# A change to a kernel

A Trainium2 kernel in Tile. Each change is traced through the code before it is run; then its result is given, and at the end why.

## The kernel

This version passes the check below. Parts that the changes do not touch are left out, as marked.

~~~python
from contextlib import ExitStack
import numpy as np
import concourse.bass as bass
import concourse.tile as tile
from concourse import bass_isa, mybir
from concourse._compat import with_exitstack
from concourse.masks import make_identity
FP = mybir.dt.float32
BF = mybir.dt.bfloat16
I32 = mybir.dt.int32
AF = mybir.ActivationFunctionType
ALU = mybir.AluOpType
AX = mybir.AxisListType
PSUM = bass.MemoryType.PSUM
DRAM = bass.MemoryType.DRAM
P = 128
D = 128
DE = 64
H = 8
EPS = 1e-5
SLOPE = 0.2
NB = 7
# ... lines 23 to 28 stand in the diff
PR = P // R
SH = 7
class Plan:
    def __init__(self, n, e, nb, groups):
        self.n, self.e, self.nb, self.groups = n, e, nb, groups
        cut = [-(-groups * p // NP) // SG * SG for p in range(NP)] + [groups]
        self.parts = list(zip(cut[:-1], cut[1:]))
        self.tiles, self.lo, self.fill = [], [], []
        for g0, g1 in self.parts:
            tiles, lo, fill = [], [], []
            for b in range(nb):
                mean = (min(e, g1 * GT * P) - g0 * GT * P) * max(0, min(P, n - b * P)) / n / R
                t = -(-int(np.ceil((mean + 4.5 * mean**0.5) / PR)) // 4) * 4
                f = min(t * PR // P, -(-int(t * PR - mean + 4.9 * mean**0.5) // P))
                tiles.append(t)
                fill.append(f)
                lo.append(t * PR - f * P)
            self.tiles.append(tiles)
            self.fill.append(fill)
            self.lo.append(lo)
        self.cap = [max(t) * PR for t in self.tiles]
        self.trash = GT * P // R
        self.rows = [nb * c + self.trash for c in self.cap]
        self.win = [
            int(np.clip(round((g + 0.5) * GT * P * n / e) - P // 2, 0, nb * P - P))
            for g in range(groups)
        ]
    def bounds(self):
        out = []
        for p in range(NP):
            first = np.arange(self.nb + 1) * self.cap[p]
            lo = first + np.array(self.lo[p] + [0])
            end = first + np.array([t * PR for t in self.tiles[p]] + [self.trash])
            out.append(np.repeat(np.stack([first, lo, end]), R, axis=1))
        return np.array(out, np.float32)
def general(
    ctx, tc, n_edges, x, xT, src, dst, ea, WqT, WkT, WeT, Wv, Wn, A1, A2, bq, bk, be, bv, bn, b1,
    b2, gamma, beta, out,
):
    nc = tc.nc
    nb = x.shape[1]
    rows = P * nb
    T = src.shape[1]
    G = T // GT
    HALF = GT * P // 2
    const = ctx.enter_context(tc.tile_pool(name="gconst", bufs=1))
    dram = ctx.enter_context(tc.tile_pool(name="gdram", bufs=1, space=DRAM))
    tq = dram.tile([rows, D], FP, name="tq")
    tk = dram.tile([rows, D], FP, name="tk")
    tv = dram.tile([rows, D], FP, name="tv")
    acc = [dram.tile([rows + P, D], FP, name=f"acc{r}") for r in range(R)]
    srcI = const.tile([P, T], I32)
    nc.sync.dma_start(out=srcI, in_=src)
    nc.vector.tensor_scalar(srcI, srcI, rows - 1, None, op0=ALU.min)
    dstI = const.tile([P, T], I32)
    nc.sync.dma_start(out=dstI, in_=dst)
    ident = const.tile([P, P], FP)
    make_identity(nc, ident)
    below = const.tile([P, P], FP)
    nc.gpsimd.memset(below, 1.0)
    nc.gpsimd.affine_select(
        out=below, in_=below, compare_op=ALU.is_gt, fill=0.0, base=0,
# ... lines 91 to 93 left out
    nc.gpsimd.iota(spare, pattern=[[0, 1]], base=rows, channel_multiplier=1,
# ... lines 95 to 97 left out
    def row_bcast(ap, n, name):
        t = const.tile([P, n], FP, name=name)
        nc.scalar.dma_start(out=t, in_=ap.to_broadcast([P, n]))
        return t
    b2_b = row_bcast(b2.rearrange("h o -> o h"), H, "b2_b")
    gamma_b = row_bcast(gamma, D, "gamma_b")
    beta_b = row_bcast(beta, D, "beta_b")
    A2s = const.tile([D, H], FP)
    nc.scalar.dma_start(out=A2s, in_=A2)
    We2 = const.tile([P, 2, D], FP)
    with tc.tile_pool(name="gprep", bufs=1) as prep, tc.tile_pool(
        name="gnodes", bufs=3
    ) as nodes, tc.tile_pool(name="gpprep", bufs=1, space=PSUM) as pprep, tc.tile_pool(
        name="gpnode", bufs=4, space=PSUM
    ) as pnode:
        zero = prep.tile([P, (nb + 1) * D], FP)
        nc.gpsimd.memset(zero, 0.0)
        for r in range(R):
            if r == 0:
                nc.scalar.dma_start(out=acc[0][rows:, :], in_=zero[:, :D])
# ... lines 118 to 121 left out
        W, WeS, bias = first_layer(nc, prep, pprep, WqT, WkT, WeT, Wv, Wn, A1, bq, bk, be, bv, bn, b1)
        nc.vector.memset(We2, 0.0)
        nc.vector.tensor_copy(We2[0:DE, 0, :], WeS[0:DE, :])
        nc.vector.tensor_copy(We2[DE:P, 1, :], WeS[DE:P, :])
        Wf = W.rearrange("k s d -> k (s d)")
        for g in range(nb // NB):
# ... lines 128 to 130 left out
            for j in range(NB):
                pn = pnode.tile([P, 4 * D], FP)
                nc.tensor.matmul(pn, xt[:, j, :], Wf, start=True, stop=True)
                nc.vector.tensor_add(
                    ns[:, :, j, :],
                    pn.rearrange("p (s d) -> p s d", s=4),
                    bias,
                )
            for s, t in enumerate((tq, tk, tv, acc[0][:rows, :])):
# ... lines 140 to 146 left out
    nc.vector.tensor_scalar(toSpare, srcF, -1.0, spare, op0=ALU.mult, op1=ALU.add)
    def gather(to, table, idx, t):
        nc.gpsimd.indirect_dma_start(
            out=to, out_offset=None, in_=table[:, :],
            in_offset=bass.IndirectOffsetOnAxis(ap=idx[:, t : t + 1], axis=0),
        )
    S = const.tile([P, T], FP)
    with tc.tile_pool(name="gea", bufs=3) as eap, tc.tile_pool(
        name="ggath", bufs=3
    ) as gp, tc.tile_pool(name="ghid", bufs=4) as hp, tc.tile_pool(
        name="gph", bufs=5, space=PSUM
    ) as php, tc.tile_pool(name="gpsc", bufs=2, space=PSUM) as pscp:
        for c0 in range(0, G, CG):
            ng = min(CG, G - c0)
            nt = ng * GT
            eat = eap.tile([P, CG, HALF], FP)
            nc.sync.dma_start(out=eat[:, :ng, :], in_=ea[:, c0 : c0 + ng, :])
            psc = pscp.tile([P, CG * GT, H], FP)
            for gi in range(ng):
                t0 = (c0 + gi) * GT
                qg = gp.tile([P, GT, D], FP)
                kg = gp.tile([P, GT, D], FP)
                for i in range(GT):
                    gather(qg[:, i, :], tq, srcI, t0 + i)
                    gather(kg[:, i, :], tk, dstI, t0 + i)
                for h in range(2):
                    ph = php.tile([D, HALF], FP)
                    nc.tensor.matmul(ph, We2[:, h, :], eat[:, gi, :], start=True, stop=False)
                    for i in range(GT // 2):
                        for n, t in enumerate((qg, kg)):
                            nc.tensor.matmul(
                                ph[:, i * P : (i + 1) * P], t[:, h * (GT // 2) + i, :], ident,
                                start=False, stop=(i == GT // 2 - 1 and n == 1),
                            )
                    low = hp.tile([D, HALF], FP)
                    nc.scalar.activation(low, ph, AF.Copy, scale=SLOPE)
                    hm = hp.tile([D, HALF], FP)
                    nc.vector.tensor_tensor(hm, ph, low, op=ALU.max)
                    for i in range(GT // 2):
                        nc.tensor.matmul(
                            psc[:, gi * GT + h * (GT // 2) + i, :],
# ... lines 188 to 201 left out
    t0 = n_edges // P
# ... lines 203 to 207 left out
    mx = const.tile([P, 1], FP)
# ... lines 209 to 214 left out
    nc.scalar.activation(S, S, AF.Exp, bias=nmx, scale=1.0 / H, accum_out=sm)
# ... lines 216 to 219 left out
    nc.vector.tensor_scalar(S, S, rs, None, op0=ALU.mult)
    with tc.tile_pool(name="gvg", bufs=3) as vp, tc.tile_pool(
        name="gsel", bufs=2 * GT + 2
    ) as sp, tc.tile_pool(name="gscr", bufs=2) as scrp, tc.tile_pool(
        name="gidx", bufs=3
    ) as ip, tc.tile_pool(name="gso", bufs=3) as op_, tc.tile_pool(
        name="gpT", bufs=4, space=PSUM
    ) as pTp, tc.tile_pool(name="gpo", bufs=4, space=PSUM) as pop:
        def front(g):
            vg = vp.tile([P, GT, D], FP)
            for i in range(GT):
                gather(vg[:, i, :], tv, dstI, g * GT + i)
            cnt = ip.tile([P, GT], FP)
            sels = []
            for q in range(GT // 4):
                pT = pTp.tile([P, 4, P], FP)
                for i in range(4):
                    t = g * GT + q * 4 + i
                    nc.tensor.transpose(
                        pT[:, i, :], srcF[:, t : t + 1].to_broadcast([P, P]), ident
                    )
                for i in range(4):
                    j = q * 4 + i
                    t = g * GT + j
                    sel = sp.tile([P, P], FP)
                    nc.vector.tensor_scalar(
                        sel, pT[:, i, :], srcF[:, t : t + 1], S[:, t : t + 1],
                        op0=ALU.is_equal, op1=ALU.mult,
                    )
                    scr = scrp.tile([P, P], FP)
                    nc.vector.scalar_tensor_tensor(
                        scr, pT[:, i, :], srcF[:, t : t + 1], below,
                        op0=ALU.is_equal, op1=ALU.mult, accum_out=cnt[:, j : j + 1],
                    )
                    sels.append(sel)
            cols = slice(g * GT, (g + 1) * GT)
            mv = ip.tile([P, GT], FP)
            nc.vector.scalar_tensor_tensor(
                mv, cnt, 1.0, toSpare[:, cols], op0=ALU.min, op1=ALU.mult
            )
            idx = ip.tile([P, GT], I32)
            nc.vector.tensor_tensor(idx, mv, srcF[:, cols], op=ALU.add)
            return vg, sels, idx
        def back(g, vg, sels, idx):
            so = op_.tile([P, GT, D], FP)
            for q in range(GT // 4):
                po = pop.tile([P, 4, D], FP)
                for i in range(4):
                    nc.tensor.matmul(
                        po[:, i, :], sels[q * 4 + i], vg[:, q * 4 + i, :], start=True, stop=True
                    )
                nc.scalar.activation(so[:, q * 4 : q * 4 + 4, :], po, AF.Copy)
            for i in range(GT):
                nc.gpsimd.indirect_dma_start(
                    out=acc[i % R][:, :],
                    out_offset=bass.IndirectOffsetOnAxis(ap=idx[:, i : i + 1], axis=0),
                    in_=so[:, i, :], in_offset=None, compute_op=ALU.add,
                )
# ... lines 278 to 284 left out
    with tc.tile_pool(name="gfin", bufs=2) as fp, tc.tile_pool(name="gst", bufs=4) as stp:
        for g in range(nb // NB):
# ... lines 287 to 289 left out
            parts = fp.tile([P, R, NB, D], FP)
# ... lines 291 to 301 left out
def first_layer(nc, prep, pprep, WqT, WkT, WeT, Wv, Wn, A1, bq, bk, be, bv, bn, b1):
# ... lines 303 to 310 left out
    cols = prep.tile([D, 3], FP)
    for i, b in enumerate((bq, bk, be)):
        nc.sync.dma_start(out=cols[:, i : i + 1], in_=b)
    W = prep.tile([D, 4, D], FP)
    nc.sync.dma_start(out=W[:, 2, :], in_=Wv)
    nc.sync.dma_start(out=W[:, 3, :], in_=Wn)
    bias = prep.tile([P, 4, D], FP)
# ... lines 318 to 330 left out
    WeS = prep.tile([P, D], FP)
# ... lines 332 to 340 left out
def two_norms(nc, fp, stp, y, xs, gamma_b, beta_b, eps, out):
    def stats(y):
        mv = stp.tile([P, NB, 2], FP)
        for j in range(NB):
            st = stp.tile([P, 6], FP)
# ... lines 346 to 371 left out
):
    nc = tc.nc
    nb = plan.nb
    T = src.shape[1]
    G = T // GT
    NBK = nb + 1
    EG = GT * P
    const = ctx.enter_context(tc.tile_pool(name="const", bufs=1))
    dram = ctx.enter_context(tc.tile_pool(name="dram", bufs=1, space=DRAM))
    qtab = dram.tile([P, nb, 3 * D], BF, name="qtab")
    kvtab = dram.tile([nb * P, 6 * D], BF, name="kvtab")
    htab = dram.tile([P, nb, D], FP, name="htab")
    atab = [dram.tile([P, nb, D], FP, name=f"atab{p}") for p in range(NP)]
    rtab = [
        [dram.tile([plan.rows[p], WR], FP, name=f"rtab{p}_{r}") for r in range(R)]
        for p in range(NP)
    ]
    dtab = dram.tile([G, EG], BF, name="dtab")
    ident = const.tile([P, P], FP)
    make_identity(nc, ident)
    identB = const.tile([P, P], BF)
    nc.vector.tensor_copy(identB, ident)
    onesF = const.tile([P, P], FP)
    nc.vector.memset(onesF, 1.0)
# ... lines 396 to 398 left out
    iotaP = const.tile([P, 1], FP)
    nc.gpsimd.iota(iotaP, pattern=[[0, 1]], base=0, channel_multiplier=1,
# ... lines 401 to 403 left out
    def row_bcast(ap, n, name):
        t = const.tile([P, n], FP, name=name)
        nc.scalar.dma_start(out=t, in_=ap.to_broadcast([P, n]))
# ... lines 407 to 409 left out
    A2s = const.tile([D, 32], FP)
    nc.vector.memset(A2s, 0.0)
    nc.scalar.dma_start(out=A2s[:, :H], in_=A2)
    b2_c = const.tile([P, 1], FP)
    nc.vector.memset(b2_c, 0.0)
    headsum = const.tile([P, 4], FP)
    nc.vector.memset(headsum, 0.0)
    for j in range(4):
        nc.scalar.dma_start(out=b2_c[32 * j : 32 * j + H, :], in_=b2)
        nc.vector.memset(headsum[32 * j : 32 * j + 32, j : j + 1], 1.0)
    fmax = max(max(f) for f in plan.fill)
    empty = const.tile([P, fmax, WR], FP)
    nc.gpsimd.memset(empty, 0.0)
    nc.vector.memset(empty[:, :, 2 * D : 2 * D + 1], -1e30)
    def fill(p):
        tiles, cap = plan.tiles[p], plan.cap[p]
        full = [b for b in range(nb) if tiles[b] == tiles[0] and plan.fill[p][b] == plan.fill[p][0]]
        sizes = [(0, len(full))] + [(b, 1) for b in range(len(full), nb) if tiles[b]]
        for b, n in sizes:
            rows, f = tiles[b] * PR, plan.fill[p][b]
            for r in range(R):
                nc.scalar.dma_start(
                    out=rtab[p][r][b * cap : (b + n) * cap, :]
                    .rearrange("(b c) w -> b c w", b=n)[:, rows - f * P : rows, :]
                    .rearrange("b (p k) w -> p b (k w)", p=P),
                    in_=empty[:, :f, :]
                    .rearrange("p (o k) w -> p o (k w)", o=1)
                    .to_broadcast([P, n, f * WR]),
                )
    fill(0)
    WeS = const.tile([P, D], FP)
    with tc.tile_pool(name="prep", bufs=1) as prep, tc.tile_pool(
        name="nodes", bufs=2
    ) as nodes, tc.tile_pool(name="pprep", bufs=1, space=PSUM) as pprep, tc.tile_pool(
        name="pnode", bufs=4, space=PSUM
    ) as pnode:
        W, We_, bias = first_layer(
            nc, prep, pprep, WqT, WkT, WeT, Wv, Wn, A1, bq, bk, be, bv, bn, b1
        )
        nc.vector.tensor_copy(WeS, We_)
        Wf = W.rearrange("k s d -> k (s d)")
        for g in range(nb // NB):
# ... lines 452 to 455 left out
            for j in range(NB):
# ... lines 457 to 460 left out
                nc.vector.tensor_add(ns[:, j, :, :], pn, bias)
            sq = nodes.tile([P, NB, 3, D], BF)
            skv = nodes.tile([P, NB, 3, 2, D], BF)
            rest = ns[:, :, 0:3, :]
            for s in range(3):
                nc.scalar.activation(sq[:, :, s, :], rest[:, :, 0, :], AF.Copy)
                nc.scalar.activation(skv[:, :, s, :, :], rest[:, :, 1:3, :], AF.Copy)
# ... lines 468 to 478 left out
            nc.sync.dma_start(
                out=qtab[:, bl, :], in_=sq.rearrange("p b s d -> p b (s d)")
            )
            nc.sync.dma_start(
                out=kvtab.rearrange("(b p) w -> p b w", p=P)[:, bl, :],
                in_=skv.rearrange("p b s t d -> p b (s t d)"),
            )
    bad = const.tile([P, 2 + 2 * NP], FP)
    blk = const.tile([P, T], BF)
    srcl = const.tile([P, T], BF)
    with tc.tile_pool(name="tmp", bufs=2) as tmp:
# ... lines 490 to 493 left out
        for c, (g0, g1) in enumerate(chunks):
            m = g1 - g0
            dI = tmp.tile([CH, EG], I32)
            nc.sync.dma_start(out=dI[:m, :], in_=dst_g[g0:g1, :])
            wn = tmp.tile([CH, 1], FP)
            nc.sync.dma_start(out=wn[:m, :], in_=win[g0:g1, :])
            dl = tmp.tile([CH, EG], BF)
            nc.vector.tensor_scalar(dl[:m, :], dI[:m, :], wn[:m, :], None, op0=ALU.subtract)
            nc.sync.dma_start(out=dtab[g0:g1, :], in_=dl[:m, :])
            nc.vector.tensor_reduce(mm[:m, 0, c : c + 1], dl[:m, :], AX.X, ALU.max)
            nc.vector.tensor_reduce(mm[:m, 1, c : c + 1], dl[:m, :], AX.X, ALU.min)
            ts = slice(g0 * GT, g1 * GT)
            sI = tmp.tile([P, CH * GT], I32)
            nc.sync.dma_start(out=sI[:, : m * GT], in_=src[:, ts])
            bI = tmp.tile([P, CH * GT], I32)
            nc.vector.tensor_scalar(
                bI[:, : m * GT], sI[:, : m * GT], SH, None, op0=ALU.logical_shift_right
            )
            nc.vector.tensor_copy(blk[:, ts], bI[:, : m * GT])
            nc.vector.scalar_tensor_tensor(
                srcl[:, ts], bI[:, : m * GT], -float(P), sI[:, : m * GT],
                op0=ALU.mult, op1=ALU.add,
            )
        lim = const.tile([P, 2], FP)
        nc.vector.tensor_reduce(lim[:, 0:1], mm[:, 0, :], AX.X, ALU.max)
        nc.vector.tensor_reduce(lim[:, 1:2], mm[:, 1, :], AX.X, ALU.min)
        nc.vector.tensor_scalar(bad[:, 0:1], lim[:, 0:1], -(P - 1.0), None, op0=ALU.add)
        nc.vector.tensor_scalar(bad[:, 1:2], lim[:, 1:2], -1.0, None, op0=ALU.mult)
    above = const.tile([P, P], BF)
    nc.gpsimd.memset(above, 1.0)
    nc.gpsimd.affine_select(
        out=above, in_=above, compare_op=ALU.is_gt, fill=0.0, base=0,
        pattern=[[1, P]], channel_multiplier=-1,
    )
    onesB = const.tile([P, P], BF)
    nc.vector.memset(onesB, 1.0)
    blkno = const.tile([P, NBK, GT], BF)
    nc.vector.tensor_copy(
        blkno, iotaF[:, :NBK].rearrange("p (b o) -> p b o", o=1).to_broadcast([P, NBK, GT])
    )
    twin = const.tile([P, GT], FP)
    nc.vector.memset(twin, 0.0)
# ... lines 536 to 551 stand in the diff
    srow = pool("srow", 3, space=DRAM)
    php = pool("ph", 2, space=PSUM)
    pscp = pool("psc", 1, space=PSUM)
    psmp = pool("psm", 1, space=PSUM)
    paccp = pool("pacc", 1, space=PSUM)
    def make(p):
        g0, g1 = plan.parts[p]
# ... lines 559 to 659 stand in the diff
                out=lim, in_=bounds[p, i + 1 : i + 2, :].to_broadcast([P, NBK * R])
            )
            nc.vector.tensor_tensor(
                lim, lim if i == 0 else runf, runf if i == 0 else lim, op=ALU.subtract
            )
            nc.vector.tensor_reduce(bad[:, 2 + 2 * p + i : 3 + 2 * p + i], lim, AX.X, ALU.max)
    units = [(p, b) for p in range(NP) for b in range(nb) if plan.tiles[p][b]]
    NU = NP * nb
    top = const.tile([1, NU + 1], FP)
    nc.vector.memset(top[:, 0:1], -3e38)
    ref = const.tile([P, NU], FP)
    nc.vector.memset(ref, 3e38)
    sums = const.tile([P, NU], FP)
    nc.vector.memset(sums, 0.0)
# ... lines 674 to 850 stand in the diff
        nc.vector.memset(none, 0.0)
        for p, b in skipped:
            nc.sync.dma_start(out=atab[p][:, b, :], in_=none)
    pm = psmp.tile([P, 4 * P], FP, name="psm")
    nc.tensor.matmul(
        pm[:, 0:1], onesF[0:1, :], top[:, last[0] : last[0] + 1], start=True, stop=True
    )
    nm = const.tile([P, 1], FP, name="nmL")
    nc.vector.tensor_scalar(nm, pm[:, 0:1], -1.0 / H, None, op0=ALU.mult)
    fac = const.tile([P, NU], FP)
    nc.scalar.activation(fac, ref, AF.Exp, bias=nm, scale=-1.0)
    zz = const.tile([P, NU], FP)
    nc.vector.tensor_mul(zz, sums, fac)
    zp = const.tile([P, 1], FP)
    nc.vector.tensor_reduce(zp, zz, AX.X, ALU.add)
    nc.tensor.matmul(pm[:, 1:2], onesF, zp, start=True, stop=True)
    rs = const.tile([P, 1], FP)
    nc.vector.reciprocal(rs, pm[:, 1:2])
    nc.vector.tensor_scalar(fac, fac, rs, None, op0=ALU.mult)
    bd = const.tile([P, 1], FP)
    nc.vector.tensor_reduce(bd, bad, AX.X, ALU.max)
    nc.tensor.matmul(pm[0:1, P : 2 * P], bd, ident, start=True, stop=True)
    b1x = const.tile([1, 1], FP)
    nc.vector.tensor_reduce(b1x, pm[0:1, P : 2 * P], AX.X, ALU.max)
    nc.vector.tensor_scalar(flag, b1x, 0.0, None, op0=ALU.is_gt)
    work.close()
    fp = pool("fin", 2)
    stp = pool("st", 4)
    for g in range(nb // NB):
        bl = slice(g * NB, (g + 1) * NB)
        xs = fp.tile([P, NB, D], FP)
        nc.sync.dma_start(out=xs, in_=x[:, bl, :])
        hs = fp.tile([P, NB, D], FP)
        nc.sync.dma_start(out=hs, in_=htab[:, bl, :])
        parts = fp.tile([P, NP, NB, D], FP)
        for p in range(NP):
            nc.sync.dma_start(out=parts[:, p, :, :], in_=atab[p][:, bl, :])
        y = hs
        for p in range(NP):
            for j in range(NB):
                u = p * nb + g * NB + j
                nc.vector.scalar_tensor_tensor(
                    y[:, j, :], parts[:, p, j, :], fac[:, u : u + 1], y[:, j, :],
                    op0=ALU.mult, op1=ALU.add,
                )
        two_norms(nc, fp, stp, y, xs, gamma_b, beta_b, eps, out[:, bl, :])
def kernel_body(tc, n, n_edges, x, xT, src, dst, dst_g, win, bounds, *rest):
    nc = tc.nc
    plan = Plan(n, n_edges, x.shape[1], src.shape[1] // GT)
    with tc.tile_pool(name="flag", bufs=1) as fpool:
        flag = fpool.tile([1, 1], I32)
        with ExitStack() as ctx:
            sorted_path(ctx, tc, plan, flag, x, xT, src, dst, dst_g, win, bounds, *rest)
# ... lines 904 to 907 left out
def kernel(**inputs):
    import concourse.bacc as bacc
    from concourse.bass_utils import run_bass_kernel_spmd as run
# ... lines 911 to 913 left out
    nb = -(-n // (P * NB)) * NB
    groups = -(-e // (P * GT))
    ep = groups * GT * P
    plan = Plan(n, e, nb, groups)
    def padded(v, rows, fill=0):
        o = np.full((rows, *v.shape[1:]), fill, v.dtype)
        o[: v.shape[0]] = v
        return o
    x = padded(a["x"], P * nb).reshape(nb, P, d)
    dst = padded(a["dst"], ep, n - 1)
    ins = {
        "x": x.transpose(1, 0, 2),
        "xT": x.transpose(2, 0, 1),
        "src": padded(a["src"], ep, nb * P).reshape(-1, P).T,
        "dst": dst.reshape(-1, P).T,
        "dst_g": dst.reshape(groups, GT * P),
        "win": np.array(plan.win, np.float32)[:, None],
        "bounds": plan.bounds(),
        "ea": padded(a["edge_attr_64"], ep)
        .reshape(groups, 2, GT * P // 2, DE)
        .transpose(1, 3, 0, 2)
        .reshape(2 * DE, groups, GT * P // 2),
# ... lines 936 to 945 left out
    arrays, args = {}, []
    for name, v in ins.items():
        v = np.ascontiguousarray(v)
        arrays[f"in_{name}"] = v
        args.append(
# ... lines 951 to 954 left out
    out = nc.dram_tensor("out_0", (P, nb, d), FP, kind="ExternalOutput").ap()
    with tile.TileContext(nc) as tc:
        kernel_body(tc, n, e, *args, out)
    r = run(nc, [arrays], core_ids=[0])
    return r.results[0]["out_0"].transpose(1, 0, 2).reshape(P * nb, d)[:n]
~~~

## The check

Each version is built for the chip and then run in the instruction-level simulator with its race detector on. The run must end, and the outputs must be finite and agree with the reference within bounds. A version can fail by a data race, a semaphore race, a deadlock, NaN or inf, wrong values, a read of memory that it has not written, or a refusal by the build. The simulator fills memory that was never written with NaN and refuses most reads of bytes that still belong to an earlier tile. Tile gives a tile its slot at its first write; tiles of one tag take their slots in the order in which the code first writes them, while other ready work may be reordered; a deadlock over slots is found when the kernel is built.

## Change 1, to the kernel above

~~~diff
--- before.py
+++ after.py
@@ -23,6 +23,8 @@
 GT = 8
 CG = 4
 SG = 1
+AHEAD = 5
+BLKS = 4
 NP = 2
 R = 4
 WR = 260
@@ -536,16 +538,18 @@
     work = ctx.enter_context(ExitStack())
     pool = lambda name, bufs, **k: work.enter_context(tc.tile_pool(name=name, bufs=bufs, **k))
     one = pool("one", 1)
-    eap = pool("ea", 2)
+    eap = pool("ea", 3)
     wp = pool("win", 3)
     lp = pool("plc", 2)
     rp = pool("rec", 3)
     pkvp = pool("pkv", 1, space=PSUM)
     pcp = pool("pcn", 1, space=PSUM)
-    bp = pool("blk", 4)
-    qp = pool("qs", 3)
+    bp = pool("blk", BLKS)
+    qp = pool("qs", BLKS)
+    slp = pool("sl", 5)
     rowp = pool("row", 2)
     hp = pool("hid", 5)
+    op_ = pool("oht", 2)
     zp_ = pool("z", 2)
     scp = pool("sc", 3)
     selp = pool("sel", 2)
@@ -559,101 +563,135 @@
         run = one.tile([P, NBK, R], FP)
         runf = run.rearrange("p b r -> p (b r)")
         nc.sync.dma_start(out=runf, in_=bounds[p, 0:1, :].to_broadcast([P, NBK * R]))
-        eat = dstb = None
-        def places(g):
-            bg = blk[:, g * GT : (g + 1) * GT]
+        data, ohds, ohs, ats, idxs, recs = {}, {}, {}, {}, {}, {}
+        def load(g):
+            if g >= g1:
+                return
+            eat = eap.tile([P, EG // 2], FP)
+            nc.sync.dma_start(out=eat, in_=ea[:, g, :])
+            dstb = eap.tile([P, EG], BF)
+            nc.sync.dma_start(out=dstb, in_=dtab[g : g + 1, :].to_broadcast([P, EG]))
+            kvw = wp.tile([P, 3, 2 * D], BF)
+            nc.sync.dma_start(
+                out=kvw.rearrange("p s w -> p (s w)"),
+                in_=kvtab[plan.win[g] : plan.win[g] + P, :],
+            )
+            data[g] = eat, dstb, kvw
+        def onehots(g):
+            if g >= g1:
+                return
+            ohd = wp.tile([P, EG], BF)
+            nc.vector.tensor_scalar(ohd, data[g][1], iotaP, None, op0=ALU.is_equal)
             oh = lp.tile([P, NBK, GT], BF)
             nc.vector.tensor_tensor(
-                oh, bg.rearrange("p (o t) -> p o t", o=1).to_broadcast([P, NBK, GT]), blkno,
-                op=ALU.is_equal,
-            )
-            pcs = []
-            for m in (above, onesB):
-                pc = pcp.tile([P, NBK, R], FP, name="pc")
-                for i in range(0, GT, R):
-                    nc.tensor.matmul(
-                        pc, m, oh[:, :, i : i + R], start=(i == 0), stop=(i == GT - R)
-                    )
-                to = lp.tile([P, NBK, R], FP, name="at") if m is above else run
-                nc.vector.tensor_add(to, pc, run)
-                pcs.append(to)
-            at = one.tile([P, GT, NBK], FP, name="ats")
+                oh,
+                blk[:, g * GT : (g + 1) * GT]
+                .rearrange("p (o t) -> p o t", o=1).to_broadcast([P, NBK, GT]),
+                blkno, op=ALU.is_equal,
+            )
+            ohds[g], ohs[g] = ohd, oh
+        def count(g, m):
+            pc = pcp.tile([P, NBK, R], FP, name="pc")
+            for i in range(0, GT, R):
+                nc.tensor.matmul(
+                    pc, m, ohs[g][:, :, i : i + R], start=(i == 0), stop=(i == GT - R)
+                )
+            return pc
+        def before(g):
+            if g >= g1:
+                return
+            pc = count(g, above)
+            at = lp.tile([P, NBK, R], FP)
+            nc.vector.tensor_add(at, pc, run)
+            ats[g] = one.tile([P, GT, NBK], FP, name="ats")
             for i in range(0, GT, R):
                 nc.vector.tensor_tensor(
-                    at[:, i : i + R, :].rearrange("p t b -> p b t"), oh[:, :, i : i + R], pcs[0],
-                    op=ALU.mult,
-                )
+                    ats[g][:, i : i + R, :].rearrange("p t b -> p b t"),
+                    ohs[g][:, :, i : i + R], at, op=ALU.mult,
+                )
+        def places(g, pc):
+            if g >= g1:
+                return
             pos = lp.tile([P, GT], FP)
-            nc.vector.tensor_reduce(pos, at, AX.X, ALU.add)
+            nc.vector.tensor_reduce(pos, ats.pop(g), AX.X, ALU.add)
+            bg = blk[:, g * GT : (g + 1) * GT]
             nc.vector.tensor_tensor(twin[:, R:], bg[:, :R], bg[:, R:], op=ALU.is_equal)
             idx = lp.tile([P, GT], I32)
             nc.vector.scalar_tensor_tensor(
                 idx, pos, float(plan.rows[p] - 2), twin, op0=ALU.min, op1=ALU.add
             )
-            return idx
-        idx = places(g0)
-        for g in range(g0, g1):
-            if (g - g0) % SG == 0:
-                ng = min(SG, g1 - g)
-                eat = eap.tile([P, SG, EG // 2], FP)
-                nc.sync.dma_start(out=eat[:, :ng, :], in_=ea[:, g : g + ng, :])
-                dstb = eap.tile([P, SG * EG], BF)
-                nc.sync.dma_start(
-                    out=dstb[:, : ng * EG],
-                    in_=dtab[g : g + ng, :].rearrange("g e -> (g e)")[None, :].to_broadcast(
-                        [P, ng * EG]
-                    ),
-                )
-            gi = (g - g0) % SG
-            kvw = wp.tile([P, 3, 2 * D], BF)
-            nc.sync.dma_start(
-                out=kvw.rearrange("p s w -> p (s w)"),
-                in_=kvtab[plan.win[g] : plan.win[g] + P, :],
-            )
-            ohd = wp.tile([P, EG], BF)
-            nc.vector.tensor_scalar(
-                ohd, dstb[:, gi * EG : (gi + 1) * EG], iotaP, None, op0=ALU.is_equal
-            )
-            rec = rp.tile([P, GT, WR], FP)
+            nc.vector.tensor_add(run, pc, run)
+            idxs[g] = idx
+        def rows(g, j):
+            eat, _, kvw = data[g]
+            ohd = ohds[g]
+            pk = pkvp.tile([P, 2, 2, 2 * D], FP, name="pkv")
+            for h in range(2):
+                for i in range(2):
+                    t = h * (GT // 2) + j + i
+                    for s in range(3):
+                        nc.tensor.matmul(
+                            pk[:, h, i, :], ohd[:, t * P : (t + 1) * P], kvw[:, s, :],
+                            start=(s == 0 and i == 0), stop=False,
+                        )
+            for i in range(2):
+                for h in range(2):
+                    nc.tensor.matmul(
+                        pk[:, h, i, :D],
+                        eat[h * DE : (h + 1) * DE, (j + i) * P : (j + i + 1) * P],
+                        WeS[h * DE : (h + 1) * DE, :], start=False, stop=(i == 1),
+                    )
+            return pk
+        def evacuate(g, j, pk):
+            if j == 0:
+                rec = rp.tile([P, GT, WR], FP)
+                nc.scalar.activation(
+                    rec[:, :, 2 * D :],
+                    srcl[:, g * GT : (g + 1) * GT]
+                    .rearrange("p (t o) -> p t o", o=1).to_broadcast([P, GT, WR - 2 * D]),
+                    AF.Copy,
+                )
+                recs[g] = rec
             nc.scalar.activation(
-                rec[:, :, 2 * D :],
-                srcl[:, g * GT : (g + 1) * GT]
-                .rearrange("p (t o) -> p t o", o=1).to_broadcast([P, GT, WR - 2 * D]),
+                recs[g].rearrange("p (h t) w -> p h t w", h=2)[:, :, j : j + 2, : 2 * D], pk,
                 AF.Copy,
             )
-            at_ = idx
-            if g + 1 < g1:
-                idx = places(g + 1)
-            yield
-            for j in range(0, GT // 2, 2):
-                pk = pkvp.tile([P, 2, 2, 2 * D], FP, name="pkv")
-                for h in range(2):
-                    for i in range(2):
-                        t = h * (GT // 2) + j + i
-                        for s in range(3):
-                            nc.tensor.matmul(
-                                pk[:, h, i, :], ohd[:, t * P : (t + 1) * P], kvw[:, s, :],
-                                start=(s == 0 and i == 0), stop=False,
-                            )
-                for i in range(2):
-                    for h in range(2):
-                        nc.tensor.matmul(
-                            pk[:, h, i, :D],
-                            eat[h * DE : (h + 1) * DE, gi, (j + i) * P : (j + i + 1) * P],
-                            WeS[h * DE : (h + 1) * DE, :], start=False, stop=(i == 1),
-                        )
-                nc.scalar.activation(
-                    rec.rearrange("p (h t) w -> p h t w", h=2)[:, :, j : j + 2, : 2 * D], pk,
-                    AF.Copy,
-                )
-                yield
+        def scatter(g):
+            rec, idx = recs.pop(g), idxs.pop(g)
             for i in range(GT):
                 nc.gpsimd.indirect_dma_start(
                     out=rtab[p][i % R][:, :],
-                    out_offset=bass.IndirectOffsetOnAxis(ap=at_[:, i : i + 1], axis=0),
+                    out_offset=bass.IndirectOffsetOnAxis(ap=idx[:, i : i + 1], axis=0),
                     in_=rec[:, i, :], in_offset=None,
                 )
+        load(g0)
+        load(g0 + 1)
+        onehots(g0)
+        before(g0)
+        places(g0, count(g0, onesB))
+        pk = None
+        for g in range(g0, g1):
+            if pk is not None:
+                evacuate(g - 1, 2, pk)
+                scatter(g - 1)
             yield
+            load(g + 2)
+            pk = rows(g, 0)
+            onehots(g + 1)
+            yield
+            evacuate(g, 0, pk)
+            yield
+            before(g + 1)
+            pk = rows(g, 2)
+            yield
+            pc = count(g + 1, onesB) if g + 1 < g1 else None
+            yield
+            places(g + 1, pc)
+            data.pop(g)
+            ohds.pop(g)
+            yield
+        evacuate(g1 - 1, 2, pk)
+        scatter(g1 - 1)
         for i in range(2):
             lim = one.tile([P, NBK * R], FP, name="lim")
             nc.sync.dma_start(
@@ -674,177 +712,236 @@
     TM = max(max(t) for t in plan.tiles)
     last = [0]
     state = {}
-    def load(p, b):
-        nt, cap = plan.tiles[p][b], plan.cap[p]
-        rt = bp.tile([P, TM, WR], FP)
-        for r in range(R):
+    def sums_of(p):
+        bs = [b for b in range(nb) if plan.tiles[p][b]]
+        plans, s0 = [], 2 * AHEAD
+        for b in bs:
+            nt = plan.tiles[p][b]
+            groups = []
+            nk = 0
+            for t0 in range(0, nt, 16):
+                m = min(16, nt - t0)
+                cw = 3 if m == 12 else 4
+                groups.append((t0, m, cw, nk))
+                nk += m // cw
+            plans.append((b, nt, groups, nk, s0))
+            s0 += 2 * nk
+        steps = {}
+        def do(step, fn, *args):
+            steps.setdefault(max(step, 0), []).append((fn, args))
+        def load(i):
+            b, nt, _, _, _ = plans[i]
+            cap = plan.cap[p]
+            rt = bp.tile([P, TM, WR], FP)
+            for r in range(R):
+                nc.sync.dma_start(
+                    out=rt[r::R, :nt, :],
+                    in_=rtab[p][r][b * cap : b * cap + nt * PR, :].rearrange(
+                        "(p t) w -> p t w", p=PR
+                    ),
+                )
+            qs = qp.tile([P, 3, D], BF)
+            nc.sync.dma_start(out=qs.rearrange("p s d -> p (s d)"), in_=qtab[:, b, :])
+            state[i] = dict(rt=rt, qs=qs, hm={}, oh={}, sel={})
+        def turn(i):
+            st, nt = state[i], plans[i][1]
+            st["sl"] = slp.tile([P, TM], BF, name="sl")
+            nc.vector.tensor_copy(st["sl"][:, :nt], st["rt"][:, :nt, 2 * D])
+            st["pT"] = pscp.tile([P, 4 * P], FP, name="psc")
+            nc.tensor.matmul(
+                st["pT"][:nt, :P], st["sl"][:, :nt], identB, start=True, stop=True
+            )
+        def turned(i):
+            st, nt = state[i], plans[i][1]
+            st["slT"] = scp.tile([TM, P], BF, name="slT")
+            nc.vector.tensor_copy(st["slT"][:nt, :], st.pop("pT")[:nt, :P])
+        def put(i):
+            st, nt = state[i], plans[i][1]
+            st["row"] = srow.tile([TM, P], BF, name="row")
+            nc.sync.dma_start(out=st["row"][:nt, :], in_=st.pop("slT")[:nt, :])
+        def spread(i):
+            st, nt = state[i], plans[i][1]
+            st["rowB"] = rowp.tile([P, TM * P], BF, name="rowB")
             nc.sync.dma_start(
-                out=rt[r::R, :nt, :],
-                in_=rtab[p][r][b * cap : b * cap + nt * PR, :].rearrange(
-                    "(p t) w -> p t w", p=PR
-                ),
-            )
-        qs = qp.tile([P, 3, D], BF)
-        nc.sync.dma_start(out=qs.rearrange("p s d -> p (s d)"), in_=qtab[:, b, :])
-        state[p, b] = rt, qs
-    def row(p, b):
-        rt, qs = state[p, b]
-        nt = plan.tiles[p][b]
-        sl = scp.tile([P, TM], BF)
-        nc.vector.tensor_copy(sl[:, :nt], rt[:, :nt, 2 * D])
-        pT = pscp.tile([P, 4 * P], FP, name="psc")
-        nc.tensor.matmul(pT[:nt, :P], sl[:, :nt], identB, start=True, stop=True)
-        slT = scp.tile([TM, P], BF)
-        nc.vector.tensor_copy(slT[:nt, :], pT[:nt, :P])
-        one_row = srow.tile([TM, P], BF)
-        nc.sync.dma_start(out=one_row[:nt, :], in_=slT[:nt, :])
-        rowB = rowp.tile([P, TM * P], BF)
-        nc.sync.dma_start(
-            out=rowB[:, : nt * P],
-            in_=one_row[:nt, :].rearrange("t e -> (t e)")[None, :].to_broadcast([P, nt * P]),
-        )
-        state[p, b] = rt, qs, sl, rowB
-    def front(p, b):
-        nt, u = plan.tiles[p][b], p * nb + b
-        rt, qs, sl, rowB = state[p, b]
-        psS = psmp.tile([P, 4 * P], FP, name="psm")
-        for t0 in range(0, nt, 16):
-            m = min(16, nt - t0)
-            cw = 3 if m == 12 else 4
-            hms = []
-            for c in range(m // cw):
-                cols = cw * P
-                e0 = (t0 + c * cw) * P
-                ohT = hp.tile([P, 4 * P], BF)
-                nc.vector.tensor_scalar(
-                    ohT[:, :cols], rowB[:, e0 : e0 + cols], iotaP, None, op0=ALU.is_equal
-                )
-                ph = php.tile([D, 4 * P], FP)
-                for s in range(3):
-                    nc.tensor.matmul(
-                        ph[:, :cols], qs[:, s, :], ohT[:, :cols],
-                        start=(s == 0), stop=False,
-                    )
-                for i in range(cw):
-                    nc.tensor.matmul(
-                        ph[:, i * P : (i + 1) * P], rt[:, t0 + c * cw + i, :D], ident,
-                        start=False, stop=(i == cw - 1),
-                    )
-                hm = hp.tile([D, 4 * P], FP)
-                nc.scalar.activation(hm[:, :cols], ph[:, :cols], AF.Copy, scale=SLOPE)
-                nc.vector.tensor_tensor(hm[:, :cols], ph[:, :cols], hm[:, :cols], op=ALU.max)
-                hms.append(hm)
-                yield
-            sw = m // 4
-            cols = sw * P
+                out=st["rowB"][:, : nt * P],
+                in_=st.pop("row")[:nt, :].rearrange("t e -> (t e)")[None, :]
+                .to_broadcast([P, nt * P]),
+            )
+        def onehot(i, t0, n, k):
+            st = state[i]
+            st["oh"][k] = op_.tile([P, 4 * P], BF, name="ohT")
+            nc.vector.tensor_scalar(
+                st["oh"][k][:, : n * P], st["rowB"][:, t0 * P : (t0 + n) * P], iotaP, None,
+                op0=ALU.is_equal,
+            )
+        def hidden(i, t0, n, k):
+            st = state[i]
+            oh = st["oh"].pop(k)
+            ph = php.tile([D, 4 * P], FP, name="ph")
+            for s in range(3):
+                nc.tensor.matmul(
+                    ph[:, : n * P], st["qs"][:, s, :], oh[:, : n * P], start=(s == 0), stop=False
+                )
+            for j in range(n):
+                nc.tensor.matmul(
+                    ph[:, j * P : (j + 1) * P], st["rt"][:, t0 + j, :D], ident,
+                    start=False, stop=(j == n - 1),
+                )
+            hm = hp.tile([D, 4 * P], FP, name="hm")
+            nc.scalar.activation(hm[:, : n * P], ph[:, : n * P], AF.Copy, scale=SLOPE)
+            st["hm"][k] = hm, ph
+        def leaky(i, n, k):
+            hm, ph = state[i]["hm"][k]
+            nc.vector.tensor_tensor(
+                hm[:, : n * P], ph[:, : n * P], hm[:, : n * P], op=ALU.max
+            )
+        def scores(i, m, cw, k0):
+            st = state[i]
+            cols = m // 4 * P
             psc = pscp.tile([P, 4 * P], FP, name="psc")
             for j in range(4):
-                c, e0 = j * sw // cw, j * sw % cw * P
+                k, e0 = k0 + j * (m // 4) // cw, j * (m // 4) % cw * P
                 nc.tensor.matmul(
-                    psc[32 * j : 32 * j + 32, :cols], A2s, hms[c][:, e0 : e0 + cols],
+                    psc[32 * j : 32 * j + 32, :cols], A2s, st["hm"][k][0][:, e0 : e0 + cols],
                     start=True, stop=True,
                 )
-            z = zp_.tile([P, 4 * P], FP)
+            z = zp_.tile([P, 4 * P], FP, name="z")
             nc.scalar.activation(z[:, :cols], psc[:, :cols], AF.Identity, bias=b2_c)
+            st["z"] = z
+        def leaky_scores(i, m):
+            z, cols = state[i]["z"], m // 4 * P
             nc.vector.scalar_tensor_tensor(
                 z[:, :cols], z[:, :cols], SLOPE, z[:, :cols], op0=ALU.mult, op1=ALU.max
             )
-            for i in range(sw):
+        def heads(i, t0, m):
+            st = state[i]
+            sw = m // 4
+            if t0 == 0:
+                st["psS"] = psmp.tile([P, 4 * P], FP, name="psm")
+            z = st.pop("z")
+            for j in range(sw):
                 nc.tensor.matmul(
-                    psS[:, t0 + i : t0 + m : sw], z[:, i * P : (i + 1) * P], headsum,
+                    st["psS"][:, t0 + j : t0 + m : sw], z[:, j * P : (j + 1) * P], headsum,
                     start=True, stop=True,
                 )
-            yield
-        S = scp.tile([P, TM], FP)
-        nc.vector.scalar_tensor_tensor(
-            S[:, :nt], sl[:, :nt], 0.0, psS[:, :nt], op0=ALU.min, op1=ALU.add
-        )
-        mx = scp.tile([P, 1], FP)
-        nc.vector.tensor_reduce(mx, S[:, :nt], AX.X, ALU.max)
-        nc.tensor.matmul(psS[0:1, P : 2 * P], mx, ident, start=True, stop=True)
-        m1 = scp.tile([1, 1], FP)
-        nc.vector.tensor_reduce(m1, psS[0:1, P : 2 * P], AX.X, ALU.max)
-        nc.vector.tensor_tensor(
-            top[:, u + 1 : u + 2], m1, top[:, last[0] : last[0] + 1], op=ALU.max
-        )
-        last[0] = u + 1
-        nc.tensor.matmul(
-            psS[:, 2 * P : 2 * P + 1], onesF[0:1, :], top[:, u + 1 : u + 2],
-            start=True, stop=True,
-        )
-        nm = ref[:, u : u + 1]
-        nc.vector.tensor_scalar(
-            nm, psS[:, 2 * P : 2 * P + 1], -1.0 / H, None, op0=ALU.mult
-        )
-        w = scp.tile([P, TM], FP)
-        nc.scalar.activation(
-            w[:, :nt], S[:, :nt], AF.Exp, bias=nm, scale=1.0 / H, accum_out=sums[:, u : u + 1]
-        )
-        state[p, b] = rt, sl, w
-        yield
-    def back(p, b):
-        rt, sl, w = state.pop((p, b))
-        nt = plan.tiles[p][b]
-        pa = paccp.tile([P, D], FP)
-        for t0 in range(0, nt, 4):
-            n = min(4, nt - t0)
-            ohs = selp.tile([P, 4, P], FP)
+        def maxima(i):
+            st, nt = state[i], plans[i][1]
+            st["S"] = scp.tile([P, TM], FP, name="S")
+            nc.vector.scalar_tensor_tensor(
+                st["S"][:, :nt], st["sl"][:, :nt], 0.0, st["psS"][:, :nt],
+                op0=ALU.min, op1=ALU.add,
+            )
+            st["mx"] = scp.tile([P, 1], FP, name="mx")
+            nc.vector.tensor_reduce(st["mx"], st["S"][:, :nt], AX.X, ALU.max)
+        def maximum(i):
+            st, u = state[i], p * nb + plans[i][0]
+            psS = st["psS"]
+            nc.tensor.matmul(psS[0:1, P : 2 * P], st.pop("mx"), ident, start=True, stop=True)
+            m1 = scp.tile([1, 1], FP, name="m1")
+            nc.vector.tensor_reduce(m1, psS[0:1, P : 2 * P], AX.X, ALU.max)
+            nc.vector.tensor_tensor(
+                top[:, u + 1 : u + 2], m1, top[:, last[0] : last[0] + 1], op=ALU.max
+            )
+            last[0] = u + 1
+        def reference(i):
+            st, u = state[i], p * nb + plans[i][0]
+            psS = st.pop("psS")
+            nc.tensor.matmul(
+                psS[:, 2 * P : 2 * P + 1], onesF[0:1, :], top[:, u + 1 : u + 2],
+                start=True, stop=True,
+            )
+            nc.vector.tensor_scalar(
+                ref[:, u : u + 1], psS[:, 2 * P : 2 * P + 1], -1.0 / H, None, op0=ALU.mult
+            )
+        def weights(i):
+            st, nt, u = state[i], plans[i][1], p * nb + plans[i][0]
+            st["w"] = scp.tile([P, TM], FP, name="w")
+            nc.scalar.activation(
+                st["w"][:, :nt], st.pop("S")[:, :nt], AF.Exp, bias=ref[:, u : u + 1],
+                scale=1.0 / H, accum_out=sums[:, u : u + 1],
+            )
+        def select(i, t0, n):
+            st = state[i]
+            ohs = selp.tile([P, 4, P], FP, name="ohs")
             nc.vector.tensor_tensor(
                 ohs[:, :n, :],
                 iotaF.rearrange("p (o e) -> p o e", o=1).to_broadcast([P, n, P]),
-                sl[:, t0 : t0 + n].rearrange("p (t o) -> p t o", o=1).to_broadcast([P, n, P]),
+                st["sl"][:, t0 : t0 + n].rearrange("p (t o) -> p t o", o=1)
+                .to_broadcast([P, n, P]),
                 op=ALU.is_equal,
             )
-            vs = selp.tile([P, 4, D], FP)
-            for i in range(n):
+            vs = selp.tile([P, 4, D], FP, name="vs")
+            for j in range(n):
                 nc.scalar.activation(
-                    vs[:, i, :], rt[:, t0 + i, D : 2 * D], AF.Copy,
-                    scale=w[:, t0 + i : t0 + i + 1],
-                )
-            for i in range(n):
+                    vs[:, j, :], st["rt"][:, t0 + j, D : 2 * D], AF.Copy,
+                    scale=st["w"][:, t0 + j : t0 + j + 1],
+                )
+            st["sel"][t0] = ohs, vs
+        def add(i, t0, n):
+            st, nt = state[i], plans[i][1]
+            if t0 == 0:
+                st["pa"] = paccp.tile([P, D], FP, name="pa")
+            ohs, vs = st["sel"].pop(t0)
+            for j in range(n):
                 nc.tensor.matmul(
-                    pa, ohs[:, i, :], vs[:, i, :], start=(t0 + i == 0), stop=(t0 + i == nt - 1)
-                )
-            yield
-        part = scp.tile([P, D], FP)
-        nc.vector.tensor_copy(part, pa)
-        nc.sync.dma_start(out=atab[p][:, b, :], in_=part)
-    def sum_(p):
-        late = iter(())
-        bs = [b for b in range(nb) if plan.tiles[p][b]]
-        for b in bs[:2]:
-            load(p, b)
-        row(p, bs[0])
-        for i, b in enumerate(bs):
-            if i + 2 < len(bs):
-                load(p, bs[i + 2])
-            for k, _ in enumerate(front(p, b)):
-                if k == 2 and i + 1 < len(bs):
-                    row(p, bs[i + 1])
-                next(late, None)
-                yield
-            for _ in late:
-                yield
-            late = back(p, b)
-        for _ in late:
-            yield
-    for p in range(NP + 1):
-        a = make(p) if p < NP else iter(())
-        b = sum_(p - 1) if p else iter(())
-        na = 4 * (plan.parts[p][1] - plan.parts[p][0]) if p < NP else 0
-        nb_ = (
-            sum(t // 4 + -(-t // 16) + 1 for t in plan.tiles[p - 1] if t) if p else 0
-        )
-        done = 0
-        for i, _ in enumerate(a):
-            if p == 0 and i == 40:
-                for k in range(1, NP):
-                    fill(k)
-            while done * na < i * nb_:
-                next(b, None)
-                done += 1
-        for _ in b:
-            pass
+                    st["pa"], ohs[:, j, :], vs[:, j, :],
+                    start=(t0 + j == 0), stop=(t0 + j == nt - 1),
+                )
+        def total(i):
+            st = state[i]
+            st["part"] = scp.tile([P, D], FP, name="part")
+            nc.vector.tensor_copy(st["part"], st.pop("pa"))
+        def store(i):
+            nc.sync.dma_start(out=atab[p][:, plans[i][0], :], in_=state.pop(i)["part"])
+        free = 0
+        for i, (b, nt, groups, nk, s0) in enumerate(plans):
+            if i < BLKS:
+                do(i, load, i)
+            do(s0 - 10, turn, i)
+            do(s0 - 9, turned, i)
+            do(s0 - 8, put, i)
+            do(s0 - 6, spread, i)
+            for t0, m, cw, k0 in groups:
+                for c in range(m // cw):
+                    s = s0 + 2 * (k0 + c)
+                    do(s - 1, onehot, i, t0 + c * cw, cw, k0 + c)
+                    do(s, hidden, i, t0 + c * cw, cw, k0 + c)
+                    do(s + 1, leaky, i, cw, k0 + c)
+                do(s + 2, scores, i, m, cw, k0)
+                do(s + 3, leaky_scores, i, m)
+                do(s + 4, heads, i, t0, m)
+            f = max(s + 4, free)
+            free = f + 2 * nk
+            do(f, maxima, i)
+            do(f + 1, maximum, i)
+            do(f + 2, reference, i)
+            do(f + 3, weights, i)
+            for j, t0 in enumerate(range(0, nt, 4)):
+                n = min(4, nt - t0)
+                do(f + 3 + 2 * j, select, i, t0, n)
+                do(f + 5 + 2 * j, add, i, t0, n)
+            if i + BLKS < len(plans):
+                do(f + 3 + 2 * j + 1, load, i + BLKS)
+            do(f + 5 + 2 * j + 1, total, i)
+            do(f + 5 + 2 * j + 2, store, i)
+        return [steps.get(s, []) for s in range(max(steps) + 1)]
+    with tc.manual_schedule():
+        for p in range(NP + 1):
+            a = make(p) if p < NP else iter(())
+            b = sums_of(p - 1) if p else []
+            na = 6 * (plan.parts[p][1] - plan.parts[p][0]) if p < NP else 0
+            done = 0
+            for i, _ in enumerate(a):
+                if p == 0 and i == 60:
+                    for k in range(1, NP):
+                        fill(k)
+                while done < len(b) and done * na < i * len(b):
+                    for fn, args in b[done]:
+                        fn(*args)
+                    done += 1
+            for step in b[done:]:
+                for fn, args in step:
+                    fn(*args)
     if len(units) < NU:
         skipped = [(p, b) for p in range(NP) for b in range(nb) if (p, b) not in units]
         none = const.tile([P, D], FP)
~~~

### Trace

1. Hunks, in order.
 - Constants: `AHEAD = 5`, `BLKS = 4`.
 - Pools: `ea` 2→3, `qs` 3→4, new `sl` with 5 and `oht` with 2. `ohT` leaves `hid`, and `sl` leaves `sc`.
 - `make`: split into `load/onehots/count/before/places/rows/evacuate/scatter`. It touches tags `eat`, `dstb`, `kvw`, `ohd`, `oh`, `at`, `ats`, `pos`, `idx`, `rec`, PSUM `pkv` and `pc`, and the running counter `run`.
 - `sum_` becomes `sums_of`, a table of numbered steps. It touches `rt`, `qs`, `sl`, `slT`, `row`, `rowB`, `ohT`, `ph`, `hm`, `psc`, `z`, `psm`, `S`, `mx`, `m1`, `w`, `ohs`, `vs`, `pa`, `part`.
 - Driver: everything sits in `tc.manual_schedule()`, `na` is 6 per group, and the fill moves to `i == 60`.

2. Premise. If code order is kept, a slot deadlock needs a tile's first write to come before the last access of the tile whose slot it takes. Each tag is therefore checked in code order. Sizes n and e are not printed. `cw = 3 if m == 12` suggests `nt` = 12, so nk = 4 chunks, a block spacing of 8 steps, and 3 select steps. nt = 16 is run beside it.

3. PSUM space. `pkv` [P,2,2,256] fp32 is 4096 B, 2 banks. `pcn` 1, `ph` 2, `psc` 1, `psm` 1, `pacc` 1. The total is 8 banks.

4. SBUF growth. `ea` gains 2 KiB + 2 KiB and `qs` gains 768 B. `ohT` goes from 5 to 2 buffers of 1 KiB, minus 3 KiB. `sl` adds a few dozen bytes. The net is about 2 KiB; the full total cannot be formed.

5. `make`, first trips. `load(g0)` and `load(g0+1)`, then `onehots(g0)`, `before(g0)`, `places(g0, count(...))`. Iteration g0: `load(g0+2)` takes the third slot of `eat`, `dstb` and `kvw`. In iteration g0+1, `load(g0+3)` takes g0's slots, whose last readers (`rows(g0, 2)`, and `onehots(g0)` for `dstb`) are already emitted. `ohd` (3 slots) has two live.

6. Does `run` still hold the right prefix? `places(g)` ends with `nc.vector.tensor_add(run, pc, run)` and runs before `before(g+1)`, which forms `pc + run`. Group g+1 thus sees all counts through g. The old code wrote the same two sums. After `places(g1-1)` the total is complete for the `lim` check. Values agree.

7. `pc` has one slot. In `before` it is written and added at once. `count(g+1, onesB)` is held over one yield until `places(g+1, pc)`, with no other `count` between. At the last group `pc` is None and `places` returns first. `ats` (1 slot) is written in `before` and popped in `places`, never two live. `idx` (2 slots): `places(g+1)` writes while idx(g) is live; idx(g-1) was scattered at the top of iteration g. Exactly two.

8. `pkv`, one slot: `rows(g,0)`, `evacuate(g,0)`, `rows(g,2)`, then `evacuate(g,2)` at the next iteration's top, before `rows(g+1,0)`. `data.pop(g)` precedes that evacuation, yet `evacuate` uses only `recs` and `srcl`. The last group is closed after the loop. Per h the tile has its own bank. i=0,s=0 starts it, and i=1 finds its bits clear and overwrites, as the Trainium skill's PSUM page states for a matmul without the first flag. The two K=64 row halves write different banks.

9. `sums_of`, names before use. Block 0: s0=10; load at step 0, then turn at 0 (inserted later), turned 1, put 2, spread 4, onehot 9, hidden 10. Blocks 1 to 3 load at steps 1 to 3, ahead of turns at 8, 16, 24. A middle block i+4 loads at f+3+2j+1 = f+8 with f = s0+10, so s0+18; its turn is at s0+32-10 = s0+22. For nt=16: load s0+20, turn s0+22. Both are in order. rt(i) is last read by the select at f+7 (f+9 for nt=16), before that load. `qs` ends earlier.

10. `psc` has one slot shared by `pT` and the scores, and `pT` lives from `turn` to `turned` one step later. Can scores fall between? Turn steps are even, turned odd, scores even. In a shared even step the scores belong to a lower block and were inserted earlier by the loop over i, and they are consumed inside the function. `pT` is then drained before the next scores.

11. `sl`, 5 slots: from s0-10 to s0+17. Turn(i+3) at s0+14 makes four live; turn(i+4) at s0+22 is after release. For nt=16 the last read is s0+19, again four. `rowB`, 2 slots: last onehot at s0+5, spread(i+2) at s0+10. `ohT` spans one step.

12. `hm`, 5 slots: chunks at s0, +2, +4, +6; scores at s0+8 were inserted before the next block's hidden at that step. Four are live. `ph` (2) is drained at s+1. `z` (2): heads at s+4 precede any scores in the same step, so `st["z"]` is not overwritten early.

13. `psm`, one slot: first heads at s0+10 = f, reference at f+2 = s0+12, next heads at s0+18. Suppose the final block is small, nt=4, nk=1: its heads come at s0+4, and the previous reference is at f_prev+2 = s0+4, inserted first. Its own f is raised to `free` = s0+10. Padded blocks with zero tiles are skipped, so nothing follows it.

14. `pa`, one slot: adds at f+5, +7, +9, total at f+10; the next first add is at f+13 or later. Within one step add(j) is inserted before select(j+1), so `ohs`/`vs` never exceed two. `S`, `mx`, `m1`, `w` and `part` each have three slots and short lives. `w` is written at f+3 before the select in that step.

15. Arithmetic. `k0 + j * (m // 4) // cw` groups as (j·sw)//cw; for m=12 that gives chunks 0..3 at e0=0, and for m=8 chunks 0,0,1,1 at 0,256. This equals the old mapping. `last[0]` advances in block order since maximum(i) precedes maximum(i+1) by 8 steps.

16. Driver. Six yields per group. The old trigger 40 at four per group needed 11 groups; 11 groups now give indices to 65, so 60 is reached. It falls in part 0, before any scatter to `rtab[1]`. Remaining steps drain in `for step in b[done:]`. `state` keys are popped by `store` before the next part reuses them.

17. Could nt be 8? Then nk=2, load(i+4) would be at s0+12 while turn(i+4) is at s0+6, a missing key. The printed lines neither give n and e nor point to that size; the special case for 12 points away. This remains the size risk, with whatever `manual_schedule` itself demands.

18. Forecast. No printed line yields a cycle, stale read or wrong value at the likely sizes. The riskiest new access is `pT` held in the only `psc` slot across a step; the even/odd placement, `do(s0 - 9, turned, i)`, closes it. A pass is expected. Should it fail, a slot deadlock at build is the likeliest form.

Verdict before the run: it passes the check (chance of passing: 82 in 100).

### Result

The version passed the check. It also gave the right result on a Trainium2 chip.

## Why change 1 passed

A near version deadlocked:

~~~text
DeadlockException: Deadlock detected!
Tile pa_53741 (needed by I-53742, InstMatmult from kernel.py::886) is waiting for a slot of tag 'pa' (without tag= or offset=, a tile's tag is its name) of pool 'pacc' (bufs=1); all of that tag's slots are held by pa_53515.
Tile vs_53790 (needed by I-53791, InstActivation from kernel.py::875) is waiting for a slot of tag 'vs' (without tag= or offset=, a tile's tag is its name) of pool 'sel' (bufs=2); all of that tag's slots are held by vs_53683, vs_53748.
If the tiles on a line above must be live at the same time, raise bufs= for their tag or give some of them another tag.
  line 1051, in kernel: with tile.TileContext(nc) as tc:
~~~

From that version to this one:

~~~diff
--- before.py
+++ after.py
@@ -894,4 +894,5 @@
         def store(i):
             nc.sync.dma_start(out=atab[p][:, plans[i][0], :], in_=state.pop(i)["part"])
+        free = 0
         for i, (b, nt, groups, nk, s0) in enumerate(plans):
             if i < BLKS:
@@ -910,5 +911,6 @@
                 do(s + 3, leaky_scores, i, m)
                 do(s + 4, heads, i, t0, m)
-            f = s + 4
+            f = max(s + 4, free)
+            free = f + 2 * nk
             do(f, maxima, i)
             do(f + 1, maximum, i)
~~~

The easiest break is the tail of `sums_of`. It takes `ns` = nt/4 select steps, while the next block's scores may need fewer chunks. `pacc` has one slot for `pa`. The first `add` of a block comes at f+5 and `total` at f+4+2·ns.

With the near version's `f = s + 4`, the next f is only 2·nk_next later. Take ns = 4 and nk_next = 1 as an example (sizes not printed). The next first `add` then falls at f+7, while the old `total` waits until f+12. In the kept code order, the new `pa` is wanted before the old one's last add and its copy.

The message shows this: `pa_53741` waits on `pa_53515`. The `vs` line fits selects of the new block alone: its first `add` waits for `pa`, so its `vs` tiles keep the two slots of `sel`; that reading is likely, since the message names no blocks.

`f = max(s + 4, free)` with `free = f + 2 * nk` puts the next f at least 2·nk later. Since nt/4 never exceeds nk (12 gives 3 against 4, 16 gives 4 against 4), the next first add, at f+5+2·nk or later, follows `total`. The message reports the one `pa` slot as held; that a slot frees only after its tile's last use is the premise of step 2, and the step distances come from the code.

The trace in hindsight. The forecast was right. Step 14 decided it: total at f+10, next first add "at f+13 or later", two `ohs`/`vs` at most. That holds through `free`, which step 13 applied to a short final block (f raised to s0+10) but only while discussing `psm`. The trace never compared a short block's nk with the previous block's select count, and it named `psc` as the riskiest place, where the near version broke on `pa` and `vs`. Steps 2, 9 and 11 to 14 rest on assumed block sizes, since n and e are not printed. The result settles the doubt of step 17 for this input: no missing `state` key arose. It also settles the doubt about `manual_schedule`.

To carry over. When a hand-written step table starts one block's tail at an offset from its own head work, compare the previous tail's length with the next block's spacing for unequal block sizes, for every tag whose slots both tails use.
